# A change to a kernel

A Trainium2 kernel in raw Bass. Each change is traced through the code before it is run; then its result is given, and at the end why.

## The inputs

From the reference program:

~~~python
kernel_name = 'mk_seq_postln_d1_jaxref_r4_9dc92a'
_drawn_inputs = setup_inputs
def setup_inputs(seed: int=0):
    np.random.seed(seed)
    _w = jnp.asarray
    def _L0_attn_setup():
        import jax, jax.numpy as jnp
        import numpy as np
        D_MODEL = 256
        D_STATE = 64
        EXPAND = 2
        D_INNER = D_MODEL * EXPAND
        DT_RANK = 32
        B, L = (4, 1024)
        key = jax.random.key(seed)
        ks = jax.random.split(key, 8)
        s = lambda fan_in: 1.0 / np.sqrt(fan_in)
        return {'x': jax.random.normal(ks[0], (B, L, D_MODEL), dtype=jnp.float32), 'W_in': jax.random.uniform(ks[1], (2 * D_INNER, D_MODEL), minval=-s(D_MODEL), maxval=s(D_MODEL)), 'conv_w': jax.random.uniform(ks[2], (D_INNER, 1, 4), minval=-s(4), maxval=s(4)), 'conv_b': jax.random.uniform(ks[3], (D_INNER,), minval=-s(4), maxval=s(4)), 'W_x': jax.random.uniform(ks[4], (DT_RANK + 2 * D_STATE, D_INNER), minval=-s(D_INNER), maxval=s(D_INNER)), 'W_dt': jax.random.uniform(ks[5], (D_INNER, DT_RANK), minval=-s(DT_RANK), maxval=s(DT_RANK)), 'b_dt': jax.random.uniform(ks[6], (D_INNER,), minval=-s(DT_RANK), maxval=s(DT_RANK)), 'W_out': jax.random.uniform(ks[7], (D_MODEL, D_INNER), minval=-s(D_INNER), maxval=s(D_INNER))}
    _L0_attn_in = _L0_attn_setup()
    def _L0_ffn_setup():
        import jax, jax.numpy as jnp
        import numpy as np
        E = 16
        K = 4
        NG = 4
        TG = 2
        SCALE = 2.5
        NORM_TOPK = True
        H = 256
        I = 128
        SH_I = I * 2
        B, S = (2, 512)
        key = jax.random.key(seed)
        ks = jax.random.split(key, 9)
        def w(k, shape, fan_in):
            return jax.random.normal(k, shape, jnp.float32) * (1.0 / np.sqrt(fan_in))
        return {'hidden_states': jax.random.normal(ks[0], (B, S, H), jnp.float32), 'gate_w': w(ks[1], (E, H), H), 'gate_bias': jnp.zeros((E,), jnp.float32), 'Wg': w(ks[2], (E, I, H), H), 'Wu': w(ks[3], (E, I, H), H), 'Wd': w(ks[4], (E, H, I), I), 'Ws_g': w(ks[5], (SH_I, H), H), 'Ws_u': w(ks[6], (SH_I, H), H), 'Ws_d': w(ks[7], (H, SH_I), SH_I)}
    _L0_ffn_in = _L0_ffn_setup()
    _d = {'L0_attn_x': _L0_attn_in['x'], 'L0_attn_W_in': _L0_attn_in['W_in'], 'L0_attn_conv_w': _L0_attn_in['conv_w'], 'L0_attn_conv_b': _L0_attn_in['conv_b'], 'L0_attn_W_x': _L0_attn_in['W_x'], 'L0_attn_W_dt': _L0_attn_in['W_dt'], 'L0_attn_b_dt': _L0_attn_in['b_dt'], 'L0_attn_W_out': _L0_attn_in['W_out'], 'L0_ffn_gate_w': _L0_ffn_in['gate_w'], 'L0_ffn_gate_bias': _L0_ffn_in['gate_bias'], 'L0_ffn_Wg': _L0_ffn_in['Wg'], 'L0_ffn_Wu': _L0_ffn_in['Wu'], 'L0_ffn_Wd': _L0_ffn_in['Wd'], 'L0_ffn_Ws_g': _L0_ffn_in['Ws_g'], 'L0_ffn_Ws_u': _L0_ffn_in['Ws_u'], 'L0_ffn_Ws_d': _L0_ffn_in['Ws_d']}
    _x0 = _d['L0_attn_x']
    _d['L0_attn_x'] = jax.random.normal(jax.random.fold_in(jax.random.key(seed), 1), (2, 2048, 256), dtype=_x0.dtype)
    del _x0
    return _d
def setup_inputs(seed=0):
    import zlib
    import numpy as np
    out = dict(_drawn_inputs(seed))
    spreads = {'L0_ffn_gate_bias': (0.0, 0.1)}
    factors = {'L0_attn_W_x': 6.592, 'L0_attn_W_dt': 6.322, 'L0_attn_b_dt': 5.03}
    for name, (base, spread) in spreads.items():
        noise = np.random.default_rng([zlib.crc32(name.encode()), seed]).standard_normal(out[name].shape)
        drawn = base * np.exp(spread * noise) if base else spread * noise
        out[name] = jnp.asarray(drawn.astype(out[name].dtype))
    for name, factor in factors.items():
        out[name] = (out[name] * factor).astype(out[name].dtype)
    return out
~~~

## The kernel

This version passes the check below. Parts that the changes do not touch are left out, as marked.

~~~python
import concourse.bass as bass
from concourse import mybir
from contextlib import ExitStack
P = 128
F32 = mybir.dt.float32
F32R = mybir.dt.float32r
BF16 = mybir.dt.bfloat16
I32 = mybir.dt.int32
ALU = mybir.AluOpType
ACT = mybir.ActivationFunctionType
AX_X = mybir.AxisListType.X
EPS = 1e-5
# ... lines 13 to 18 left out
def mamba_moe(nc, x_tok, x_T, w_in_T, conv_w, conv_b, w_x_T, w_dt_T, b_dt, w_out_T,
              gate_w_T, gate_bias, wg_T, wu_T, wd_T, ws_g_T, ws_u_T, ws_d_T, out, seq_len):
    N, D = x_tok.shape
    DI = w_in_T.shape[1] // 2
    R = w_dt_T.shape[0]
    TAPS = conv_w.shape[2]
    E, _, I = wg_T.shape
    SH = ws_d_T.shape[0]
    T = 512
    NT = N // T
    SUB = T // P
    KD, KI, KS = D // P, DI // P, SH // P
# ... lines 31 to 34 left out
    HT = NT // HALVES
# ... lines 36 to 50 left out
    with ExitStack() as ctx:
# ... lines 52 to 117 left out
        sg = p1sb("sg", [P, KS, T])
        sh = p1sb("sh", [P, KS, T])
        wsd = p1sb("wsd", [P, KS, D])
# ... lines 121 to 123 left out
        before = p1sb("before", [P, NG, NG])
# ... lines 125 to 127 left out
        var, root_z_, root_h_, rstd, shift = (p1sb(n, [P, SUB]) for n in ("var", "root_z", "root_h", "rstd", "shift"))
# ... lines 129 to 147 left out
        row.append(p1sb("row2", [P, SUB, ROW]))
# ... lines 149 to 180 left out
        names = """w_in_x0_in w_in_x1_in w_in_z0_in w_in_z1_in w_x_in w_dt_in w_out_in gate_in w_sgu_in w_sd_in consts_in bias_in
            win_h win_l wdt_h wdt_l wdt_step gw_h gw_l wsgu_h wsgu_l
            ones_ready keep_one keep_ready pre_zero pool_set id_ready tri_ready before_ready const_ready
            xT_in xtok_in x_hi_done x_lo_done x_mm z_mm x_evac z_evac halo_in halo_step halo_done conv_step halo_added
            xc_done m_done
            wx_mm dt_hi dt_lo dt_ones wdt_mm abs_done exp_done ln_done sp_done y_done
            wout_mm ln_in bn bn_mv norm_step norm_ready x1_done xt_mm x1T_h x1T_l
            logit_mm logit_out gate_mm gate_sum gate_exp route_step place_step sel_done rank_mm routed sent0 sent1 sent2
            sgu_mm ssilu h_done sd_mm res_done
# ... lines 190 to 203 left out
        def at_least(eng, name, n):
            if isinstance(n, int) and n <= 0:
                return
            eng.wait_ge(s[name], n)
# ... lines 208 to 291 left out
        TABLE_TILE = HT + 2
# ... lines 293 to 313 left out
        def _(sp_):
# ... lines 315 to 401 left out
            def load_weights_down():
# ... lines 403 to 405 left out
                at_least(sp_, "sgu_mm", KS * NT)
# ... lines 407 to 456 left out
        def _(pool):
# ... lines 458 to 497 left out
            def gate_product(t, chunks):
                at_least(pool, "wout_mm", 2 * t)
                for c in chunks:
                    at_least(pool, "xc_done", KI * t + c + 1)
                    at_least(pool, "z_evac", KI * t + c + 1)
                    nc.gpsimd.tensor_tensor(m[:, c, :], xc[:, c, :], zs[:, c, :], ALU.mult).then_inc(s["m_done"], 1)
            def send(t, blocks=range(SUB)):
                at_least_alone(pool, "routed", t + 1)
                at_least_alone(pool, "x1_done", SUB * (t + 1))
                for b in blocks:
                    for k in range(TOP):
                        nc.gpsimd.indirect_dma_start(
                            out=x_buf, out_offset=bass.IndirectOffsetOnAxis(ap=row_id[t % ROWS][:, b, k:k + 1], axis=0),
                            in_=row[t % ROWS][:, b, :], in_offset=None).then_inc(s[f"sent{t % ROWS}"], 16)
            pool.wait_ge(s["keep_one"], 2)
            pool.wait_ge(s["keep_ready"], N // seq_len)
            pool.wait_ge(s["consts_in"], 32)
            halo(0)
            gate_product(0, range(0, 2))
            halo(1)
            at_least(pool, "x_lo_done", 2)
            gate_product(0, range(2, KI))
            def first_tile():
                at_least(pool, "norm_ready", 1)
                gate_product(1, range(0, 2))
                halo(2)
# ... lines 524 to 547 stand in the diff
            for t in range(1, NT - 1):
                tile(t)
            last_tile(NT - 1)
            def send_results(j, u):
                q, slot, turn, par = quad(j, u)
                if isinstance(q, int) and q == LATE_SENDS:
                    send(NT - 1)
                y_sent = out_buffer(q)
                at_least_alone(pool, "y_evac", q + 1)
                at_least_alone(pool, "y_id_done", 2 * SUB * (q + 1))
                for i in range(SUB):
                    nc.gpsimd.indirect_dma_start(
                        out=y_buf, out_offset=bass.IndirectOffsetOnAxis(ap=y_ids[:, q % IDS, i:i + 1], axis=0),
                        in_=y_sent[:, i, :], in_offset=None, bounds_check=TOP * N - 1, oob_is_err=False) \
                      .then_inc(s[f"y_sent{out_slot(q)}_{half_of(j, u)}"], 16)
            each_quad(send_results)
        def split_mm(pe, o, w_hi, w_lo, v_hi, v_lo, start, stop):
            pe.matmul(o, w_hi, v_hi, start=start, stop=False)
            pe.matmul(o, w_hi, v_lo, start=False, stop=False)
            return pe.matmul(o, w_lo, v_hi, start=False, stop=stop)
        @block.tensor
        def _(pe):
            def project(o, t, j):
# ... lines 571 to 579 left out
            def z_proj(t, c):
# ... lines 581 to 585 left out
                else:
                    at_least(pe, "z_evac", KI * t + c - 1)
                project(psum[:, z_bank(c), :], t, KI + c).then_inc(s["z_mm"], 1)
            def dt_in(t):
                at_least(pe, "z_evac", KI * t + KI - 1)
# ... lines 591 to 604 left out
                    pe.matmul(psum[:, dt_bank(t, c), :], wdt[:, c * P:(c + 1) * P], dt[:, :],
                              start=True, stop=True).then_inc(s["wdt_mm"], 1)
            def out_proj_by_pairs(t):
                if 0 < t < NT - 1:
                    at_least(pe, "sp_done", PAIRS * (t + 1))
                for i in range(PAIRS):
                    at_least(pe, "y_done", PAIRS * t + i + 1)
                    for b in range(SUB):
                        o = psum[:, 4 + b // 2, (b % 2) * D:(b % 2 + 1) * D]
                        for c in (2 * i, 2 * i + 1):
                            mm = pe.matmul(o, m[:, c, b * P:(b + 1) * P], wout[:, c, :], start=c == 0 and b % 2 == 0,
                                           stop=c == KI - 1 and b % 2 == 1)
                        if b % 2 and i == PAIRS - 1:
                            mm.then_inc(s["wout_mm"], 1)
            def transposes(t):
                at_least(pe, "x1_done", SUB * (t + 1))
                for k in range(KD):
                    for b in range(SUB):
                        mm = pe.transpose(psum[:, 4 + k, b * P:(b + 1) * P], row[t % ROWS][:, b, k * P:(k + 1) * P], ident[:, :])
                    mm.then_inc(s["xt_mm"], 1)
            def gate(t):
                if t == 0:
                    pe.wait_ge(s["gw_h"], 1)
# ... lines 628 to 634 stand in the diff
                    pe.matmul(o, gw_split[:, k, :], x1T_hi[:, k, :], start=k == 0, stop=False)
                    mm = pe.matmul(o, gw_split[:, k, :], x1T_lo[:, k, :], start=False, stop=k == KD - 1)
                mm.then_inc(s["logit_mm"], 1)
            def gate_turn(t):
                at_least(pe, "logit_out", t + 1)
                for b in range(SUB):
                    mm = pe.transpose(psum[:, 3, b * 2 * E:(b + 1) * 2 * E], logits[:, b * P:(b + 1) * P],
                                      ident[0:2 * E, 0:2 * E])
                mm.then_inc(s["gate_mm"], 1)
            def shared_up(t, i):
                at_least(pe, "res_done", 2 * t)
                at_least(pe, "h_done", KS * t + i)
                for j in range(2):
                    c = slice(j * SH + i * P, j * SH + (i + 1) * P)
                    for k in range(KD):
                        mm = split_mm(pe, psum[:, 6 + j, :], wsgu_hi[:, k, c], wsgu_lo[:, k, c],
                                      x1T_hi[:, k, :], x1T_lo[:, k, :], k == 0, k == KD - 1)
                mm.then_inc(s["sgu_mm"], 1)
            def ranks(t, logits_read):
                at_least(pe, "sel_done", t + 1)
                at_least(pe, "routed", t)
                at_least(pe, "gate_sum", logits_read)
                first, end = 2 * SUB * E, (3 * SUB + 1) * E
                pe.matmul(psum[:, 3, first:end], tri[:, :], sel_5[:, :, :].rearrange("p b e -> p (b e)"),
                          start=True, stop=False)
                for b in range(SUB):
                    mm = pe.matmul(psum[:, 3, first + (b + 1) * E:end].rearrange("p (b e) -> p b e", e=E), ones[:, :],
                                   sel[:, b:b + 1, :].to_broadcast([P, SUB - b, E]), start=False, stop=b == SUB - 1)
                if t == NT - 1:
                    at = end
                    for b in range(CUTS[-1]):
                        n = sum(cut > b for cut in CUTS)
                        mm = pe.matmul(psum[:, 3, at + (len(CUTS) - n) * E:at + len(CUTS) * E]
                                       .rearrange("p (b e) -> p b e", e=E), ones[:, :],
                                       sel[:, b:b + 1, :].to_broadcast([P, n, E]), start=b == 0, stop=b == CUTS[-1] - 1)
                mm.then_inc(s["rank_mm"], 1)
            def shared_down(t, blocks=range(SUB)):
                at_least(pe, "h_done", KS * (t + 1))
                for b in blocks:
                    o = psum[:, 6 + b // 2, (b % 2) * D:(b % 2 + 1) * D]
                    for c in range(KS):
                        mm = pe.matmul(o, sh[:, c, b * P:(b + 1) * P], wsd[:, c, :], start=c == 0, stop=c == KS - 1)
# ... lines 677 to 685 left out
            def first_tile():
                x_proj(1, 0)
                dt_out(0, range(0, 2))
                x_proj(1, 1)
                dt_out(0, range(2, KI))
                z_proj(1, 0)
                z_proj(1, 1)
                x_proj(1, 2)
                x_proj(1, 3)
                at_least(pe, "sp_done", 1)
                spin(11, 4)
                pe.wait_ge(s["w_out_in"], 16)
                out_proj_by_pairs(0)
                z_proj(1, 2)
                z_proj(1, 3)
                spin(13, 6)
                transposes(0)
                dt_in(1)
                gate(0)
            def tile(t):
                x_proj(t + 1, 0)
                dt_out(t, range(0, 2))
                if t > 1:
# ... lines 709 to 719 stand in the diff
                shared_up(t - 1, 1)
                x_proj(t + 1, 3)
                z_proj(t + 1, 2)
# ... lines 723 to 728 stand in the diff
                for _ in range(n):
                    pe.matmul(psum[:, bank, 0:P], ident[:, :], ident[:, :], start=True, stop=True)
            pe.wait_ge(s["id_ready"], 1)
            at_least(pe, "x_hi_done", 1)
            spin(5)
            pe.wait_ge(s["win_h"], 1)
            pe.wait_ge(s["win_l"], 1)
            for c in range(2):
                x_proj(0, c)
            pe.wait_ge(s["win_h"], 2)
            pe.wait_ge(s["win_l"], 2)
            for c in range(2):
                z_proj(0, c)
            pe.wait_ge(s["win_h"], 3)
            pe.wait_ge(s["win_l"], 3)
            x_proj(0, 2)
            pe.wait_ge(s["win_h"], 4)
            pe.wait_ge(s["win_l"], 4)
            z_proj(0, 2)
            x_proj(0, 3)
            z_proj(0, 3)
            spin(7)
# ... lines 751 to 815 left out
            def iteration(j, u):
                q = u
                if q + 2 < NQ:
                    turn_x(j, u + 2)
                if q == 1:
                    shared_down(NT - 1)
                    turn_act(j, u)
                if q >= 1:
                    down(j, u - 1, tile_experts(q - 1))
                experts = tile_experts(q + 1) if q + 1 < NQ else None
                if q != 1:
                    turn_act(j, u)
                if q == 0:
                    shared_up(NT - 1, 1)
                if q + 1 < NQ:
                    gate_up(j, u + 1, experts)
                if q == LATE_TABLE:
                    table_mm(1)
                if q == LATE_RANKS:
                    ranks(NT - 1, NT)
            t = NT - 1
            shared_down(t - 2, range(2, 3))
            dt_out(t, range(0, 2))
            shared_down(t - 2, range(3, SUB))
            gate_turn(t - 1)
# ... lines 841 to 854 stand in the diff
            shared_up(t, 0)
            gate_turn(t)
            each_quad(iteration)
            down(0, NQ - 1, tile_experts(NQ - 1))
            for b in LATE_BLOCKS[:-1]:
                u = late_slot(b)
                terms = TOP
                if b in DIRECT:
                    at_least(pe, f"y_in{u}", 16)
                else:
                    terms = TOP // 2
                    at_least(pe, "y_paired", PAIRED.index(b) + 1)
                if b == LAST_BLOCKS[0]:
                    at_least(pe, "y_evac", NQ)
                mm = pe.matmul(sum_of(b // SUB, b % SUB), ident[:, :], res[:, b, :], start=True, stop=False)
                for k in range(terms):
                    mm = pe.matmul(sum_of(b // SUB, b % SUB), ident[:, :], y_in[u][:, k, :], start=False,
                                   stop=k == terms - 1)
                mm.then_inc(s["y_total"], 1)
        @block.scalar
        def _(act):
            A = nc.scalar.activation
# ... lines 877 to 890 left out
            def silu_z(t, chunks):
                for c in chunks:
                    at_least(act, "z_mm", KI * t + c + 1)
                    at_least(act, "m_done", KI * (t - 1) + c + 1)
                    A(zs[:, c, :], psum[:, z_bank(c), :], ACT.Silu).then_inc(s["z_evac"], 1)
# ... lines 896 to 915 left out
            def normalize(t):
                at_least(act, "norm_ready", t + 1)
# ... lines 918 to 922 left out
            def x1T_high(t):
                at_least(act, "sgu_mm", KS * t)
# ... lines 925 to 931 left out
            def gate_exp(t):
                at_least(act, "gate_sum", t + 1)
                A(score[:, :, :], score[:, :, :], ACT.Exp, scale=-1.0).then_inc(s["gate_exp"], 1)
            def shared_silu(t, i):
                at_least(act, "sgu_mm", KS * t + i + 1)
# ... lines 937 to 963 left out
            def tile(t, more=True):
# ... lines 965 to 969 left out
                gate_exp(t - 1)
# ... lines 971 to 1077 left out
            def iteration(j, u):
                q = u
                gate_silu(j, u)
                if q == 0:
                    gate_out(NT - 1)
                    for k in range(KD):
                        x_high(j, u + 1, k)
                    shared_silu(NT - 1, 0)
                if q + 2 < NQ:
                    for k in range(KD):
                        x_high(j, u + 2, k)
                if q < SETTLED:
                    if q >= 1:
                        result(j, u - 1)
                    act_high(j, u)
                    result_rows(j, u)
                else:
                    result_rows(j, u)
                    act_high(j, u)
                    result(j, u - 1)
                if q == 0:
                    shared_silu(NT - 1, 1)
                if q == LATE_GATE:
                    gate_exp(NT - 1)
            t = NT - 1
            gate_out(t - 1)
# ... lines 1104 to 1111 stand in the diff
            at_least(act, "w_stored", 16 * PIECES)
            at_least(act, "w_low", PIECES)
            for k in range(KD):
                x_high(0, 0, k)
            normalize(t)
            x1T_high(t)
            each_quad(iteration)
            result(0, NQ - 1)
            for k in range(len(NORMS)):
                out_norm(k)
        @block.vector
        def _(dve):
            V = nc.vector
            def f32(ap):
                return ap.bitcast(F32)
            counted = {"route_step": 0, "place_step": 0, "norm_step": 0, "o_norm": 0}
            def mark(ins, name):
                counted[name] += 1
                ins.then_inc(s[name], 1)
            def seen(name, but=0):
                dve.wait_ge(s[name], counted[name] - but)
            def root_bits(v, half_bits, name):
                seen(name)
# ... lines 1135 to 1141 left out
            def root_h(y, z, h, name):
                seen(name)
                mark(V.tensor_tensor(h, z, y, ALU.mult), name)
# ... lines 1145 to 1157 left out
            def inverse_root(v, half_bits, y, z, h, name):
# ... lines 1159 to 1161 left out
                root_h(y, z, h, name)
                root_once(y, z, h, name)
                root_h(y, z, h, name)
# ... lines 1165 to 1167 left out
            def conv_tap(t, c, d):
                n = HALO * (KI * t + c)
                if d == 1:
                    at_least(dve, "x_evac", KI * t + c + 1)
                    at_least(dve, "halo_in", KI * t + c + 1)
                else:
                    at_least(dve, "conv_step", n + d - 1)
                V.scalar_tensor_tensor(xc[:, c, d:T], psum[:, x_bank(c), 0:T - d],
                                       taps[:, c, HALO - d:HALO - d + 1], xc[:, c, d:T],
                                       ALU.mult, ALU.add).then_inc(s["conv_step"], 1)
            def conv(t, c):
                for d in range(1, HALO + 1):
                    conv_tap(t, c, d)
# ... lines 1181 to 1232 left out
            def norm_shift(t):
                seen("norm_step")
                V.scalar_tensor_tensor(shift[:, :], mv[:, :, 0], -1.0, rstd[:, :],
                                       ALU.mult, ALU.mult).then_inc(s["norm_ready"], 1)
# ... lines 1237 to 1247 left out
            def shared_act(t, i):
                at_least(dve, "ssilu", KS * t + i + 1)
                at_least(dve, "sd_mm", 2 * t)
                V.tensor_tensor(sh[:, i, :], sg[:, i, :], psum[:, 7, :], ALU.mult).then_inc(s["h_done"], 1)
# ... lines 1252 to 1266 left out
            def gate_one(t):
                dve.wait_ge(s["gate_exp"], t + 1)
                mark(V.tensor_scalar(flat(sfc[:, :, :]), flat(score[:, :, :]), 1.0, None, ALU.add), "route_step")
            def gate_score(t):
                seen("route_step")
                mark(V.reciprocal(flat(score[:, :, :]), flat(sfc[:, :, :])), "route_step")
            def gate_biased(t):
                seen("route_step")
                mark(V.tensor_tensor(sfc[:, :, :], score[:, :, :],
                                     gbias[:, :].unsqueeze(1).to_broadcast([P, SUB, E]), ALU.add), "route_step")
            def group_pairs(t):
                grp = flat(sfc[:, :, :]).rearrange("p (g j k) -> p g j k", j=2, k=2)
                seen("route_step")
                mark(V.tensor_tensor(pair_max[:, :, :], grp[:, :, :, 0], grp[:, :, :, 1], ALU.max), "route_step")
                mark(V.tensor_tensor(pair_sum[:, :, :], grp[:, :, :, 0], grp[:, :, :, 1], ALU.add), "route_step")
            def group_sums(t):
                seen("route_step")
                mark(V.tensor_tensor(g1[:, :], pair_max[:, :, 0], pair_max[:, :, 1], ALU.add), "route_step")
                mark(V.tensor_tensor(g2[:, :], pair_sum[:, :, 0], pair_sum[:, :, 1], ALU.max), "route_step")
            def group_score(t):
                seen("route_step")
                mark(V.tensor_tensor(gsc[:, :], g1[:, :], g2[:, :], ALU.max), "route_step")
            def route(t):
                gate_one(t)
                gate_score(t)
                gate_biased(t)
                group_pairs(t)
                group_sums(t)
# ... lines 1295 to 1299 left out
                mark(V.tensor_tensor(cmp_a, other, one, ALU.is_gt), "route_step")
                mark(V.tensor_tensor(cmp_b, other, one, ALU.is_equal), "route_step")
            def group_ties(t):
                seen("route_step")
                mark(V.tensor_tensor(cmp_b, cmp_b, before[:, :, :].unsqueeze(1).to_broadcast([P, SUB, NG, NG]),
                                     ALU.mult), "route_step")
            def group_better(t):
                seen("route_step")
                mark(V.tensor_tensor(cmp_a, cmp_a, cmp_b, ALU.add), "route_step")
            def group_rank(t):
                seen("route_step")
                mark(V.tensor_reduce(g1[:, :], cmp_a.rearrange("p b g k -> p (b g) k"), axis=AX_X, op=ALU.add), "route_step")
            def group_cap(t):
                seen("route_step")
                mark(V.tensor_scalar(gcap[:, :], g1[:, :], GROUPS_KEPT - 0.5, -CAP_STEP, ALU.subtract, ALU.mult), "route_step")
            def pick_kept(t):
                pk = picked[:, :, :].rearrange("p b (g j) -> p (b g) j", j=EG)
                sf = sfc[:, :, :].rearrange("p b (g j) -> p (b g) j", j=EG)
                seen("route_step")
                mark(V.tensor_tensor(pk, sf, gcap[:, :].unsqueeze(2).to_broadcast([P, SUB * NG, EG]), ALU.min), "route_step")
            def pick_top(t):
                seen("route_step")
                for b in range(SUB):
                    mark(V.max(top8[:, b, :], picked[:, b, :]), "route_step")
            def pick(t):
                group_compare(t)
                group_ties(t)
                group_better(t)
                group_rank(t)
                group_cap(t)
                pick_kept(t)
                pick_top(t)
            def choose_compare(t):
                fourth = top8[:, :, TOP - 1:TOP].to_broadcast([P, SUB, E])
                seen("route_step")
                mark(V.tensor_tensor(equal[:, :, :], picked[:, :, :], fourth, ALU.is_equal), "route_step")
                mark(V.tensor_tensor(above[:, :, :], picked[:, :, :], fourth, ALU.is_gt), "route_step")
            def choose_place(t):
                seen("route_step", 1)
                mark(V.tensor_tensor_scan(flat(posn[:, :, :]), flat(block_start[:, :, :]), flat(equal[:, :, :]), 0.0,
                                          ALU.mult, ALU.add), "route_step")
            def choose_above(t):
                seen("route_step", 1)
                mark(V.tensor_reduce(nabove[:, :], above[:, :, :], axis=AX_X, op=ALU.add), "route_step")
            def choose_order(t):
                seen("route_step")
                mark(V.tensor_tensor(posn[:, :, :], posn[:, :, :],
                                     nabove[:, :].unsqueeze(2).to_broadcast([P, SUB, E]), ALU.add), "route_step")
            def choose_ties(t):
                seen("route_step")
                mark(V.scalar_tensor_tensor(posn[:, :, :], posn[:, :, :], float(TOP), equal[:, :, :],
                                            ALU.is_le, ALU.mult), "route_step")
            def choose_sel(t):
                seen("route_step")
                V.tensor_tensor(sel[:, :, :], posn[:, :, :], above[:, :, :], ALU.add).then_inc(s["sel_done"], 1)
            def choose(t):
                choose_compare(t)
                choose_place(t)
                choose_above(t)
                choose_order(t)
                choose_ties(t)
                choose_sel(t)
            def weigh_chosen(t):
                dve.wait_ge(s["sel_done"], t + 1)
                mark(V.tensor_tensor(wsel[:, :, :], score[:, :, :], sel[:, :, :], ALU.mult), "route_step")
            def slot_chosen(t):
                dve.wait_ge(s["sel_done"], t + 1)
                mark(V.tensor_tensor_scan(flat(slots[:, :, :]), flat(ones_f[:, 0:SUB, :]), flat(sel[:, :, :]), 0.0,
                                          ALU.mult, ALU.add), "route_step")
            def weight_sum(t):
                seen("route_step", 1)
                mark(V.tensor_reduce(wsum[:, :], wsel[:, :, :], axis=AX_X, op=ALU.add), "route_step")
            def weight_guard(t):
                seen("route_step")
                mark(V.tensor_scalar(wsum[:, :], wsum[:, :], 1e-20, None, ALU.add), "route_step")
            def weight_norm(t):
                seen("route_step")
                mark(V.reciprocal(nabove[:, :], wsum[:, :]), "route_step")
            def weights_to_rows(t):
                at_least(dve, f"sent{t % ROWS}", 16 * SUB * TOP * (t // ROWS))
                seen("route_step")
                mark(V.scalar_tensor_tensor(row[t % ROWS][:, :, D:D + E], wsel[:, :, :], SCALE,
                                            nabove[:, :].unsqueeze(2).to_broadcast([P, SUB, E]),
                                            ALU.mult, ALU.mult), "route_step")
            def slots_to_rows(t):
                at_least(dve, f"sent{t % ROWS}", 16 * SUB * TOP * (t // ROWS))
                seen("route_step")
                mark(V.scalar_tensor_tensor(row[t % ROWS][:, :, D + E:ROW], slots[:, :, :], float(TOP * T * t),
                                            tok_row[:, :].unsqueeze(2).to_broadcast([P, SUB, E]),
                                            ALU.add, ALU.add), "route_step")
            def fill_rows(t):
                weigh_chosen(t)
                slot_chosen(t)
                weight_sum(t)
                weight_guard(t)
                weight_norm(t)
                weights_to_rows(t)
                slots_to_rows(t)
            def place_rank(t):
                dve.wait_ge(s["rank_mm"], t + 1)
                rank = psum[:, 3, 2 * SUB * E:3 * SUB * E].rearrange("p (b e) -> p b e", e=E)
                before_t, behind_t = (counts[:, t + i:t + i + 1, :] for i in range(2))
                mark(V.tensor_tensor(posn[:, :, :], rank, before_t.to_broadcast([P, SUB, E]), ALU.add), "place_step")
                mark(V.tensor_tensor(behind_t.squeeze(1), before_t.squeeze(1),
                                     psum[:, 3, 3 * SUB * E:(3 * SUB + 1) * E], ALU.add), "place_step")
                if t == NT - 1:
                    at = (3 * SUB + 1) * E
                    V.tensor_tensor(cut_counts[:, :, :], before_t.to_broadcast([P, len(CUTS), E]),
                                    psum[:, 3, at:at + len(CUTS) * E].rearrange("p (b e) -> p b e", e=E), ALU.add) \
                     .then_inc(s["cut_done"], 1)
            def place_rows(t):
                seen("place_step", 1)
                mark(V.scalar_tensor_tensor(posn[:, :, :], posn[:, :, :], 1.0, sel[:, :, :],
                                            ALU.add, ALU.mult), "place_step")
            def place_top(t):
                seen("place_step")
                for b in range(SUB):
                    mark(V.max(pos8[:, b, :], posn[:, b, :]), "place_step")
            def place_ids(t):
                seen("place_step")
                V.tensor_scalar(row_id[t % ROWS][:, :, :], pos8[:, :, 0:TOP], 1.0, None, ALU.subtract).then_inc(s["routed"], 1)
            def place(t):
                place_rank(t)
                place_rows(t)
                place_top(t)
                place_ids(t)
# ... lines 1426 to 1433 left out
            def first_ends():
                then(V.tensor_tensor(full_i, counts[:, HT, :], region, ALU.subtract))
                then(V.tensor_scalar(full_i, full_i, tile_bits, None, ALU.arith_shift_right))
                then(V.tensor_copy(full[:, :], full_i))
                then(V.tensor_scalar(full_step[:, :], full[:, :], -float(P), float(CAP), ALU.mult, ALU.add))
                then(V.tensor_tensor_scan(full_ends[:, :], ones_row(E), full[:, :], 0.0, ALU.mult, ALU.add))
# ... lines 1440 to 1496 left out
            def first_tile():
                conv(1, 0)
                conv(1, 1)
# ... lines 1500 to 1502 left out
                conv(1, 2)
                conv(1, 3)
                conv_halo(1, 1)
                weights_low(PIECES_OF[0][0])
                dve.wait_ge(s["wsgu_h"], 1)
                V.tensor_tensor(wsgu_lo[:, :, :], wsgu_f, f32(wsgu_hi[:, :, :]), ALU.subtract).then_inc(s["wsgu_l"], 1)
                for h in range(2):
                    norm_sum(0, h)
                    norm_stats(0, h)
                layer_norm(0)
                weights_low(PIECES_OF[0][1])
                x1T_low(0)
                weights_low(PIECES_OF[0][2])
                x_low(2)
                dt_low(1)
                weights_low(PIECES_OF[0][3])
            root = dict(y=rstd[:, :], z=root_z_[:, :], name="norm_step")
            root_of = dict(root, h=root_h_[:, :])
            def tile(t, more=True):
                n, r, p = t + 1, t - 1, t - 2
                placed = p >= 0
                if placed:
                    weigh_chosen(p)
                    slot_chosen(p)
                    residual_half(p, 0)
                    weight_sum(p)
# ... lines 1529 to 1534 stand in the diff
                softplus_sum(t, 0)
# ... lines 1536 to 1561 stand in the diff
                shared_act(r, 0)
                conv_tap(n, 2, 1)
                group_compare(r)
                conv_tap(n, 2, 2)
                group_ties(r)
                conv_tap(n, 2, 3)
                group_better(r)
                norm_sum(t, 0)
                group_rank(r)
                norm_stats(t, 0)
                group_cap(r)
                norm_sum(t, 1)
                pick_kept(r)
                norm_stats(t, 1)
                pick_top(r)
                for b in range(SUB):
                    norm_mean(t, b)
                choose_compare(r)
                norm_var(t)
                choose_place(r)
                root_bits(var[:, :], half_bits[:, :], "norm_step")
                choose_above(r)
                root_guess(rstd[:, :], half_bits[:, :], "norm_step")
                choose_order(r)
                root_z(var[:, :], **root)
                choose_ties(r)
                root_h(**root_of)
                choose_sel(r)
                root_once(**root_of)
                root_h(**root_of)
                root_series(root_z_[:, :], root_h_[:, :], "norm_step")
                root_series_end(root_z_[:, :], root_h_[:, :], "norm_step")
                root_last(**root)
                norm_shift(t)
# ... lines 1596 to 1609 stand in the diff
                    x_low(t + 2)
                if t == TABLE_TILE:
                    first_rows()
                dt_low(n)
                if t < 2:
                    weights_low(PIECES_OF[t][3])
            V.memset(keep[:, :], 1.0).then_inc(s["keep_one"], 1)
            V.memset(halo_x[:, :, :], 0.0).then_inc(s["keep_one"], 1)
            V.memset(dt[3 * R:KDT, :].bitcast(F32), 1.0).then_inc(s["dt_ones"], 1)
            dve.wait_ge(s["keep_one"], 2)
            for t in range(0, NT, seq_len // T):
                V.memset(keep[:, t:t + 1], 0.0).then_inc(s["keep_ready"], 1)
            V.memset(ones_f[:, :, :], 1.0).then_inc(s["pre_zero"], 1)
            V.memset(block_start[:, :, 1:E], 1.0).then_inc(s["pre_zero"], 1)
            V.memset(block_start[:, :, 0:1], 0.0).then_inc(s["pre_zero"], 1)
            V.memset(sel_5[:, SUB:, :], 0.0).then_inc(s["pre_zero"], 1)
            x_low(0)
            for n, i in enumerate((0, 2, 1, 3)):
                dve.wait_ge(s["win_h"], n + 1)
                V.tensor_tensor(win_lo[:, :, win_half(i)], win_f[:, :, win_half(i)], f32(win_hi[:, :, win_half(i)]),
                                ALU.subtract).then_inc(s["win_l"], 1)
                if n == 2:
                    dve.wait_ge(s["consts_in"], 32)
                    conv(0, 0)
            for c in range(KI):
                if c > 0:
                    conv(0, c)
# ... lines 1637 to 1706 left out
            def late_first(q):
                if q == LATE_GATE + 1:
                    group_compare(NT - 1)
                    group_ties(NT - 1)
                    group_better(NT - 1)
                    group_rank(NT - 1)
                    group_cap(NT - 1)
                    pick_kept(NT - 1)
                if q == LATE_GATE + 2:
                    fill_rows(NT - 1)
                if q == LATE_RANKS + 1:
                    place(NT - 1)
# ... lines 1719 to 1724 left out
            def late_last(q):
                if q == LATE_GATE:
                    route(NT - 1)
                if q == LATE_GATE + 1:
                    pick_top(NT - 1)
# ... lines 1730 to 1733 left out
                    second_rows()
            def iteration(j, u):
                q = u
                weigh(j, u)
                if q == 0:
                    for k in range(KD):
                        turned_low(j, u + 1, k)
                    gate_logits(NT - 1)
                    shared_act(NT - 1, 0)
                if q == 1:
                    residual(NT - 1)
                if q + 2 < NQ:
                    for k in range(KD):
                        turned_low(j, u + 2, k)
                if q in HALF_QUADS:
                    pair_half(HALF_QUADS.index(q))
                late_first(q)
                act_low(j, u)
                if q == 0:
                    shared_act(NT - 1, 1)
                late_last(q)
                if q in SUM_QUADS:
# ... lines 1756 to 1830 stand in the diff
                pair_half(i)
                sum_pair(i)
            norm(0)
            def pair(b):
                u = late_slot(b)
                at_least(dve, f"y_in{u}", 16)
                V.tensor_tensor(y_in[u][:, 0:2, :], y_in[u][:, 0:2, :], y_in[u][:, 2:4, :], ALU.add) \
                 .then_inc(s["y_paired"], 1)
            def total_stats(b, first):
                at_least(dve, "y_total", min(b - SUB * HG + 2 - b % 2, len(LATE_BLOCKS) - 1))
                V.bn_stats(o_stats[:, b - first, :], sum_of(b // SUB, b % SUB)).then_inc(s["o_bn"], 1)
            at_least(dve, "o_ready", 1)
            first, end = NORMS[1]
            for n, b in enumerate(MOST_BLOCKS[2:]):
                pair(b)
                if n >= 3 and first + n - 3 < end:
                    total_stats(first + n - 3, first)
            for b in range(first + n - 2, end):
                total_stats(b, first)
            norm(1)
            first = NORMS[2][0]
            at_least(dve, "o_ready", 2)
# ... lines 1853 to 1918 left out
~~~

## The check

Each version is built for the chip and then run in the instruction-level simulator with its race detector on. The run must end, and the outputs must be finite and agree with the reference within bounds. A version can fail by a data race, a semaphore race, a deadlock, NaN or inf, wrong values, a read of memory that it has not written, or a refusal by the build. The simulator fills memory that was never written with NaN and refuses most reads of bytes that still belong to an earlier tile.

## Change 1, to the kernel above

~~~diff
--- before.py
+++ after.py
@@ -524,24 +524,22 @@
             def tile(t):
                 at_least(pool, "y_done", PAIRS * t + 1)
                 gate_product(t, range(2, KI))
-                if t > 2:
-                    send(t - 3, range(3, SUB))
+                if t == NT - 2:
+                    return
                 if t > 1:
                     send(t - 2, range(0, 1))
-                if t == NT - 2:
-                    return
+                    at_least(pool, "h_done", KS * (t - 1) + 1)
+                    send(t - 2, range(1, 2))
                 at_least(pool, "norm_ready", t + 1)
                 gate_product(t + 1, range(0, 2))
                 if t > 1:
-                    send(t - 2, range(1, 2))
+                    send(t - 2, range(2, 3))
                 halo(t + 2)
                 if t > 1:
-                    send(t - 2, range(2, 3))
+                    send(t - 2, range(3, SUB))
             def last_tile(t):
-                send(t - 3, range(1, 2))
-                at_least(pool, "norm_ready", t)
+                send(t - 3)
                 gate_product(t, range(0, KI))
-                send(t - 3, range(2, SUB))
                 send(t - 2)
                 send(t - 1)
             first_tile()
@@ -628,7 +626,7 @@
                     pe.wait_ge(s["gw_l"], 1)
                 at_least(pe, "x1T_l", KD * (t + 1))
                 at_least(pe, "z_evac", KI * min(t + 2, NT))
-                if t == NT - 1:
+                if t >= NT - 2:
                     at_least(pe, "routed", t)
                 o = psum[0:2 * E, 3, :]
                 for k in range(KD):
@@ -709,11 +707,11 @@
                     shared_down(t - 2, range(2, SUB))
                 gate_turn(t - 1)
                 x_proj(t + 1, 1)
+                if t > 1:
+                    ranks(t - 2, t)
                 z_proj(t + 1, 0)
                 dt_out(t, range(2, KI))
                 shared_up(t - 1, 0)
-                if t > 1:
-                    ranks(t - 2, t)
                 x_proj(t + 1, 2)
                 out_proj_by_pairs(t)
                 z_proj(t + 1, 1)
@@ -723,6 +721,9 @@
                 z_proj(t + 1, 3)
                 shared_down(t - 1, range(0, 2))
                 transposes(t)
+                if t == NT - 2:
+                    at_least(pe, "z_evac", KI * NT)
+                    ranks(t - 1, t)
                 dt_in(t + 1)
                 gate(t)
             def spin(n, bank=SPARE_BANK):
@@ -841,14 +842,13 @@
             dt_out(t, range(2, KI))
             table_mm(0)
             shared_up(t - 1, 0)
-            ranks(t - 2, t)
             out_proj_by_pairs(t)
             shared_up(t - 1, 1)
             at_least(pe, "table_done", 2)
             turn_x(0, 0)
+            ranks(t - 1, t)
             shared_down(t - 1)
             transposes(t)
-            ranks(t - 1, t)
             gate_up(0, 0, tile_experts(0))
             gate(t)
             turn_x(0, 1)
@@ -1104,8 +1104,8 @@
             abs_part(t, range(0, 2))
             log_part(t, range(0, 2))
             abs_part(t, range(2, KI))
+            gate_exp(t - 1)
             log_part(t, range(2, KI))
-            gate_exp(t - 1)
             shared_silu(t - 1, 0)
             shared_silu(t - 1, 1)
             at_least(act, "wout_mm", 2 * NT)
@@ -1529,6 +1529,8 @@
                     slots_to_rows(p)
                     weight_guard(p)
                     weight_norm(p)
+                    if t == TABLE_TILE:
+                        first_ends()
                     residual_half(p, 1)
                     weights_to_rows(p)
                     gate_logits(r)
@@ -1536,26 +1538,27 @@
                 if not placed:
                     gate_logits(r)
                 softplus_product(t, 0)
-                conv(n, 0)
+                if placed:
+                    place_rank(p)
+                conv_tap(n, 0, 1)
+                if placed:
+                    place_rows(p)
+                conv_tap(n, 0, 2)
+                conv_tap(n, 0, 3)
+                if placed:
+                    place_top(p)
+                    place_ids(p)
                 softplus_sum(t, 1)
                 gate_one(r)
                 softplus_product(t, 1)
                 gate_score(r)
                 conv_tap(n, 1, 1)
-                if placed:
-                    place_rank(p)
                 gate_biased(r)
                 conv_tap(n, 1, 2)
-                if placed:
-                    place_rows(p)
                 group_pairs(r)
                 conv_tap(n, 1, 3)
-                if placed:
-                    place_top(p)
                 group_sums(r)
                 conv_halo(n, 0)
-                if placed:
-                    place_ids(p)
                 group_score(r)
                 if t < 2:
                     weights_low(PIECES_OF[t][0])
@@ -1596,14 +1599,25 @@
                 shared_act(r, 1)
                 conv(n, 3)
                 conv_halo(n, 1)
-                if t == TABLE_TILE:
-                    first_ends()
                 if t < 2:
                     weights_low(PIECES_OF[t][1])
                 else:
                     for i in PIECES_OF[t]:
                         weights_low(i)
+                if t == NT - 2:
+                    weigh_chosen(r)
+                    slot_chosen(r)
+                    weight_sum(r)
+                    place_rank(r)
+                    weight_guard(r)
+                    place_rows(r)
+                    weight_norm(r)
+                    place_top(r)
+                    place_ids(r)
                 x1T_low(t)
+                if t == NT - 2:
+                    weights_to_rows(r)
+                    slots_to_rows(r)
                 if t < 2:
                     weights_low(PIECES_OF[t][2])
                 if more:
@@ -1756,75 +1770,67 @@
                     sum_pair(SUM_QUADS.index(q))
             t = NT - 1
             r, p = t - 1, t - 2
-            weigh_chosen(p)
-            slot_chosen(p)
             residual_half(p, 0)
-            weight_sum(p)
-            slots_to_rows(p)
-            weight_guard(p)
-            weight_norm(p)
             residual_half(p, 1)
-            weights_to_rows(p)
             gate_logits(r)
             table_out(0)
             softplus_sum(t, 0)
+            gate_one(r)
             softplus_product(t, 0)
-            place_rank(p)
-            place_rows(p)
-            place_top(p)
+            gate_score(r)
+            gate_biased(r)
             softplus_sum(t, 1)
-            place_ids(p)
-            gate_one(r)
+            group_pairs(r)
             softplus_product(t, 1)
-            gate_score(r)
+            group_sums(r)
             shared_act(r, 0)
-            gate_biased(r)
-            group_pairs(r)
-            group_sums(r)
             group_score(r)
             group_compare(r)
+            group_ties(r)
+            group_better(r)
             norm_sum(t, 0)
-            group_ties(r)
+            group_rank(r)
             norm_stats(t, 0)
-            group_better(r)
+            group_cap(r)
+            pick_kept(r)
             norm_sum(t, 1)
-            group_rank(r)
+            pick_top(r)
             norm_stats(t, 1)
-            group_cap(r)
+            choose_compare(r)
             for b in range(SUB):
                 norm_mean(t, b)
-            pick_kept(r)
+            choose_place(r)
             norm_var(t)
-            pick_top(r)
+            choose_above(r)
             root_bits(var[:, :], half_bits[:, :], "norm_step")
-            choose_compare(r)
+            choose_order(r)
             root_guess(rstd[:, :], half_bits[:, :], "norm_step")
-            choose_place(r)
+            choose_ties(r)
             root_z(var[:, :], **root)
-            choose_above(r)
+            choose_sel(r)
             root_h(**root_of)
-            choose_order(r)
+            weigh_chosen(r)
             root_once(**root_of)
+            slot_chosen(r)
+            root_h(**root_of)
             shared_act(r, 1)
-            root_h(**root_of)
-            choose_ties(r)
             root_series(root_z_[:, :], root_h_[:, :], "norm_step")
-            choose_sel(r)
+            weight_sum(r)
             root_series_end(root_z_[:, :], root_h_[:, :], "norm_step")
-            weigh_chosen(r)
+            weight_guard(r)
             root_last(**root)
-            slot_chosen(r)
+            place_rank(r)
             norm_shift(t)
-            weight_sum(r)
+            place_rows(r)
+            weight_norm(r)
+            place_top(r)
+            place_ids(r)
+            weights_to_rows(r)
+            slots_to_rows(r)
             at_least(dve, "w_stored", 16 * PIECES)
             for k in range(KD):
                 turned_low(0, 0, k)
-            weight_guard(r)
-            slots_to_rows(r)
-            weight_norm(r)
-            weights_to_rows(r)
             x1T_low(t)
-            place(r)
             residual(r)
             each_quad(iteration)
             for i in range(len(SUM_QUADS), BLOCK_PAIRS):
~~~

### Trace

1. The hunks, in order.
 - Pool `tile`/`last_tile`: the sends of `row[t % ROWS]` and `row_id` are regrouped, an `h_done` wait is added, the `norm_ready` wait in `last_tile` goes.
 - PE `gate`: the `routed` wait now also holds at NT-2. It guards bank 3.
 - PE `tile`: `ranks(t - 2, t)` moves before `z_proj(t + 1, 0)`; at NT-2, `ranks(t - 1, t)` is added after a `z_evac` wait. Bank 3, `rank_mm`.
 - PE last tile: `ranks(t - 2, t)` goes and `ranks(t - 1, t)` moves up.
 - Act: `gate_exp(t - 1)` moves before the second `log_part`.
 - DVE `tile`: `first_ends()` moves up, and `place_*` of p is spread over the first conv. Touches `counts`, `posn`, `pos8`, `row_id`.
 - DVE `tile` at NT-2: weighing and placing of r are added around `x1T_low(t)`. Touches `wsel`, `slots`, `nabove`, `row`, `routed`.
 - DVE last tile: the work for p goes, and that for r is reordered.

2. Sizes. The input gives N = 2*2048 = 4096, so NT = 8, with SUB = 4, KI = 4, KS = 2, KD = 2. ROWS, HT and TOP are set in unprinted lines. Row buffers `sent0` to `sent2` make ROWS = 3, and `K = 4` makes TOP = 4.

3. Is every tile still sent once? Pool tiles 2, 3, 4 and 5 send blocks 0:1, 1:2, 2:3 and 3:4 of tiles 0, 1, 2 and 3. Tile 6 returns first. `last_tile(7)` sends 4, 5 and 6, and `send(NT - 1)` remains in `send_results`. Coverage is complete.

4. Can the new `h_done` wait block? At t=2 it wants 2*1+1 = 3, from `shared_act(1, 0)` in DVE tile 2. That needs `ssilu` and PE `shared_up(1, 0)`. The pool work behind the wait is the rest of the sends of tile 0, `gate_product(3, ...)` and `halo(4)`, used by later stages. The old `norm_ready` wait for t+1 stood even later in the DVE stream. At t=5 it wants 9, likewise supplied by tile 5. No cycle appears.

5. Does removing `norm_ready` in `last_tile` expose `m`? `gate_product(7, ...)` waits `wout_mm` >= 14, so `out_proj_by_pairs(6)` has read `m`; `xc_done` and `z_evac` cover its inputs. Those three waits are enough for `m`.

6. Ranks in a middle tile, t=4: `ranks(2, 4)` waits `sel_done` >= 3, `routed` >= 2 and `gate_sum` >= 4. The DVE emits `choose_sel(2)` in tile 3, `place_ids(1)` in tile 3, and `gate_logits(3)` in tile 4 before `place_rank(2)`. `gate_turn(3)` precedes the ranks on PE. No cycle. The guard of `z_proj(5, 1)` is in unprinted lines and is still issued after the ranks, as before.

7. The added `ranks(5, 6)`: it waits `sel_done` >= 6, `routed` >= 5, `gate_sum` >= 6 and `z_evac` >= 32. `silu_z(7, 3)` needs `m_done` >= 28, which pool tile 6 gives by `gate_product(t, range(2, KI))` before it returns. Whether Act issues that silu ahead of work depending on `dt_in(7)` is not printed, so a stall here cannot be excluded or shown. `gate(6)` then overwrites bank 3 only after `at_least(pe, "routed", t)` = 6, which `place_ids(5)` raises after `place_rank(5)` read the bank. The bank reuse is closed.

8. `first_ends()` reads `counts[:, HT, :]`. With HT = 4, if HALVES is 2, `place_rank(3)` wrote it in DVE tile 5, and `seen("place_step")` in that tile's `place_top` waited for it. The temporaries are not printed.

9. Is `sel` overwritten while PE reads it? `choose_sel(5)` in tile 6 follows `place_rank(4)`, which waited `rank_mm` >= 5. `choose_sel(6)` follows `place_rank(5)` with `rank_mm` >= 6. Both are ordered. `posn` passes from choosing to placing in queue order with `seen` waits: `place_rows` uses `seen("place_step", 1)`, and only the `counts` write is excepted.

10. The `route_step` counting at NT-2: `weigh_chosen(5)` and `slot_chosen(5)` mark, then `weight_sum` sees all but the last, so `wsel` is complete. `weight_guard` and `weight_norm` see all. The counts agree.

11. What does `routed` promise to the pool? `send(t)` waits `at_least_alone(pool, "routed", t + 1)` and `x1_done` >= SUB*(t+1), then its DMAs read `in_=row[t % ROWS][:, b, :]`, the entire row of ROW columns. Columns 0:D come from the normalization; `weights_to_rows` writes D:D+E and `slots_to_rows` writes D+E:ROW. Nothing else in `send` waits for those two writes. Before the change both preceded `place_ids`: in `tile` for p, in the last tile for p and for r (before `place(r)`), and late through `fill_rows` before `place`. So `routed` covered them by queue order and by `seen("route_step")` in later steps.

12. The new order in the last tile, r = 6: `place_top(r)`, `place_ids(r)`, `weights_to_rows(r)`, `slots_to_rows(r)`. `place_ids(6)` ends in `.then_inc(s["routed"], 1)`, taking it to 7. Pool is in `last_tile(7)`: `send(4)`, `gate_product(7)`, `send(5)`, then `send(6)` waiting for `routed` >= 7. `x1_done` >= 28 was met long before, since `transposes(6)` waited for it in PE tile 6 and the choice of tile 6 depends on that gate. So the increment by `place_ids(6)` releases the indirect DMAs on `row[0]` while DVE still has to write `row[0][:, :, D:ROW]`. The DMA read and the two DVE writes have no semaphore between them.

13. Could another wait close it? `weights_to_rows(6)` waits `sent0` >= 16*4*4*2 = 512. That covers tiles 0 and 3 only, and orders the write after older reads, not the new read after the write. The marks go to `route_step`, which `send` never waits on. Nothing closes it.

14. The same at NT-2, r = 5: `place_ids(r)` sets `routed` to 6, then `x1T_low(t)`, then the row writes of `row[2]`. `send(5)` comes after `gate_product(7, range(0, KI))`, which wants `wout_mm` 14, `z_evac` 32 and `xc_done` 32; the conv for tile 7 is emitted before `place_ids(5)`. The Act line that raises `xc_done` is not printed, so an indirect order is possible there. Step 12 stands without it.

15. `row_id[2]` rewritten by `place_ids(5)` ahead of the `sent2` wait: tile 2's DMAs also read `row[2]`, whose columns 0:D the tile 5 normalization rewrites before the gate of tile 5, so an indirect order probably exists. That guard is unprinted.

16. Weighing. The unordered pair on `row[0][:, :, D:ROW]` (DVE writes against `send(6)`) exists on every schedule; a late write would also give stale weights and slots, but the race detector meets the pair itself. A deadlock from step 7 is only possible. The forecast is a data race.

Verdict before the run: it fails with a data race (chance of passing: 4 in 100).

### Result

The version failed with a data race.

~~~text
RaceCondition: Single-core race (core 0)
WRITE(row2) without proper synchronization with prior op READ(row2) that updates sent2 to 288, but this WRITE only waited on sent2 >= 256. The prior op is SDMA packets on SWDGE queue 0 (qPoolDynamic) engines 0,1,2,3,4,5,6,7,8,9,10,11,12,13,14,15 (#81 on engine 0).
Prior Instruction I-2004 :  PL DMACopy out=[dt.float32@x_buf_set:[[288, 67712], [1, 288]]] in=[dt.float32@row2_set:[[1152, 128], [1, 288]], dt.int32@row_id2_set+1:[[16, 128], [1, 1]], R[Pool_last_index_2002]] queue=qPoolDynamic mode=Copy oob_is_err=True cce_op=AluOpType.bypass single_packet=False ant_dge_precooked=False  update:S[sent2]+=16
Current Instruction I-15454 : DVE TensorScalarPtr wait:S[route_step]>=190 out=[dt.float32@row2_set+256:[[1152, 128], [288, 4], [1, 16]]] in=[dt.float32@equal_set:[[64, 128], [1, 64]], 2.5, dt.float32@nabove_set:[[4, 128], [1, 4], [0, 16]]] op0=AluOpType.mult reverse0=False op1=AluOpType.mult reverse1=False apply_transpose=False is_tensor_scalar_addr=False is_scalar_tensor_tensor=True is_tensor_tensor_scan=False negate_second_output=False  update:S[route_step]++1
~~~

## Trying a fix

Step 14 left this pair open. `sent2 >= 256` is the wait of `weights_to_rows(5)`; the DMA reaching 288 is the second of `send(5)`, block 0, k=1. `place_ids(5)` released it before the row writes. Step 12 names the same slip for tile 6. Both row writes must precede `place_top` and `place_ids`.

~~~diff
--- before.py
+++ after.py
@@ -1613,10 +1613,9 @@
                     place_rows(r)
                     weight_norm(r)
+                    weights_to_rows(r)
+                    slots_to_rows(r)
                     place_top(r)
                     place_ids(r)
                 x1T_low(t)
-                if t == NT - 2:
-                    weights_to_rows(r)
-                    slots_to_rows(r)
                 if t < 2:
                     weights_low(PIECES_OF[t][2])
@@ -1824,8 +1823,8 @@
             place_rows(r)
             weight_norm(r)
+            weights_to_rows(r)
+            slots_to_rows(r)
             place_top(r)
             place_ids(r)
-            weights_to_rows(r)
-            slots_to_rows(r)
             at_least(dve, "w_stored", 16 * PIECES)
             for k in range(KD):
~~~

`routed` now rises only after both row writes, in both places, so `send(5)` and `send(6)` follow them, and their increments follow the `sent2` and `sent0` waits. Those waits count tiles 2, and 0 and 3, all sent by pool tile 5, so no cycle appears. The remaining risk is a fault hidden behind this one: storage shared between `slots` and `posn`, or an unprinted guard in the last tile. A pass is likely. Chance of passing: 82 in 100.

The patched version passed the check.

The run confirms that tile 5's row writes now precede the increment; the tile 6 hunk was not tested alone, and the patched version was not run on a chip. The patch cures the fault and gives up `x1T_low(6)` ahead of tile 5's row writes. "Both row writes must precede `place_top` and `place_ids`" asks too much: `place_top` fills `pos8`; only `place_ids` raises `routed`.

## Why change 1 failed

`send` waits on `routed` and `x1_done`, and its DMAs read `in_=row[t % ROWS][:, b, :]`. The rule, from the code: columns D:ROW, which `x1_done` does not cover, must be written before `place_ids` raises `routed`. The starting kernel placed both writes ahead of it in each printed sequence.

A chip is harmed too: engines synchronize only through semaphores, so tile 5 may be sent with old weights and slots.

The trace in hindsight. The forecast was right. Steps 11 and 12 decided it, and they hold on this point.

Step 12 followed tile 6 on `row[0]`; the run met the pair of step 14 first. That step's doubt, "an indirect order is possible there", is settled: the race detector found none.

Step 1 is inexact in "the work for p goes": `residual_half(p, 0)` and `residual_half(p, 1)` stay in the DVE's last tile; only the weighing and placing of p go. Step 2 is inexact in "ROWS, HT and TOP are set in unprinted lines": `HT = NT // HALVES` is printed, and HALVES is left out.

Steps 7, 8, 14 and 15 rest partly on left-out lines. So does step 11, for the late `fill_rows` order and for "`seen("route_step")` in later steps": before `place(r)` and before the last tile's `place_ids(p)`, no printed line has such a wait after `weights_to_rows`.

The patched version keeps step 7's early ranks and passes, so they bring no deadlock in the simulator. Step 15's doubt on `row_id[2]` was not reported; the patch puts the `sent2` wait back ahead of `place_ids(5)`.

To carry over. When a change moves an increment that releases a DMA, list every column the DMA reads and check that each writer still precedes that increment or another that is waited for before the DMA is issued; a wait on the previous use of the buffer does not order the new read.
